# A change to a kernel

A Trainium2 kernel in raw Bass. Each change is traced through the code before it is run; then its result is given, and at the end why.

## The inputs

From the reference program:

~~~python
kernel_name = 'mk_adj_resnorm_d4_adj_r2_0249e4'
~~~

The reference program's inputs, by name, type and shape:

~~~text
x: float32 [8, 1024, 128]
adj: float32 [1024, 1024]
L0_gnn_weight: float32 [128, 128]
L0_gnn_bias: float32 [128]
L1_gnn_q: float32 [128, 128]
L1_gnn_k: float32 [128, 128]
L1_gnn_v: float32 [128, 128]
L2_gnn_g_w: float32 [257]
L2_gnn_g_b: float32 []
L2_gnn_weight: float32 [128, 128]
L2_gnn_bias: float32 [128]
L3_gnn_weight: float32 [3, 1, 128, 128]
L3_gnn_bias: float32 [1, 1, 128]
~~~

## The kernel

This version passes the check below. Parts that the changes do not touch are left out, as marked.

~~~python
import concourse.bass as bass
from concourse import mybir
from contextlib import ExitStack
import numpy as np
F32 = mybir.dt.float32
F16 = mybir.dt.float16
U32 = mybir.dt.uint32
ALU = mybir.AluOpType
ACT = mybir.ActivationFunctionType
AX = mybir.AxisListType
B, N, D = 8, 1024, 128
P = 128
C = N // P
HALF = 512
EPS = 1e-5
NORM_FLOOR = 1e-12
MIN_MAX = 1e-30
POW2_MASK = 0x7F800000
X_UP = 16.0
SUM_UP = 4096.0
SJ_UP = 1024.0
W_DOWN = 1.0 / 32
Q_DOWN = 1.0 / 4
ADJ_UP = 256.0
LAP_UP = 64.0
LO_UP = 2048.0
P_UP = 16.0
Y0_DOWN = 1.0 / 1024
Y2_DOWN = 1.0 / 1024
TANH_CAP = 8.0
ROOT, ARG, SHIFT = 5, 6, 7
LN_ARG = 5
LN_LINKS = 6
WEIGHTS_AT = 3
V_CHUNKS = 4
AVW = 130
RING = 4
AHEAD = 3
class Count:
    def __init__(self, eng, sem, b, per):
        self.eng, self.sem, self.base, self.per, self.n = eng, sem, b * per, per, 0
    def mark(self, ins):
        ins.then_inc(self.sem, 1)
        self.n += 1
    def wait(self):
        self.eng.wait_ge(self.sem, self.base + self.n)
    def link(self, ins):
        self.mark(ins)
        self.wait()
    def end(self):
        assert self.n == self.per, (self.n, self.per)
def adj_resnorm(nc, x, adj, w0, b0, q, k, v, gw, gb, w2, b2, w3, b3, out):
    ctx = ExitStack()
    with ctx:
        def sb(name, shape, dt=F32):
            return ctx.enter_context(nc.sbuf_tensor(name, shape, dt))
        def ps(name, shape):
            return ctx.enter_context(nc.psum_tensor(name, shape, F32))
        def sem(name):
            return ctx.enter_context(nc.semaphore(name))
# ... lines 61 to 68 left out
        w2_sb = sb("w2_sb", [P, D])
# ... lines 70 to 72 left out
        b0_bc, b2_bc, b3_bc, wj_bc, wi_bc = (sb(n_, [P, D]) for n_ in ("b0_bc", "b2_bc", "b3_bc", "wj_bc", "wi_bc"))
        wr_gb = sb("wr_gb", [P, 2])
        wmax, wpow, winv = (sb(n_, [P, 5]) for n_ in ("wmax", "wpow", "winv"))
        coef = sb("coef", [P, 8])
        c_w0, c_tanh, c_v, c_l2, c_u, c_o = (coef[:, j:j + 1] for j in range(6))
# ... lines 78 to 82 left out
        x1 = sb("x1", [P, C, D])
# ... lines 84 to 90 left out
        x2 = sb("x2", [P, C, D])
# ... lines 92 to 95 left out
        sig = sb("sig", [P, C])
        tmp = sb("tmp", [P, C, D])
        xs = sb("xs", [P, 4])
        xb = sb("xb", [P, 2, P])
        r2b = sb("r2b", [P, D])
        x3 = sb("x3", [P, C, D])
# ... lines 102 to 115 left out
        r0 = ps("r0", [P, N])
        r1 = ps("r1", [P, N])
        av = ps("av", [P, 3, HALF])
        m7 = ps("m7", [P, HALF])
        r2 = av[:].rearrange("p a n -> p (a n)")[:, 0:N]
        def cd(ap):
            return ap.rearrange("p (c d) -> p c d", c=C)
        names = ("w_in wq_in x_in ident_ok const_ok qk_t qk_c m_cp m_mm w_max w_sum w_red w_ok wj_c "
# ... lines 124 to 130 left out
        S = {n_: sem(n_) for n_ in names}
        adj_in = [sem(f"adj_in{c}") for c in range(C)]
        block = ctx.enter_context(nc.Block())
        def half(h):
            return slice(h * HALF, (h + 1) * HALF)
        def chunk(c):
            return slice(c * P, (c + 1) * P)
        def half_chunks(h):
            return slice(h * C // 2, (h + 1) * C // 2)
        def is_first(i, n):
            return isinstance(i, int) and i == n
        def iterations(eng, body):
            body(-1, True, False, False, False)
            body(0, True, True, False, False)
            body(1, True, True, True, False)
            body(2, True, True, True, True)
            with eng.Fori(3, B - 1) as i:
                body(i, True, True, True, True)
            body(B - 1, False, True, True, True)
            body(B, False, False, True, True)
            body(B + 1, False, False, False, True)
        x_v = x.rearrange("b (c p) d -> b p c d", p=P)
        @block.sync
        def _(sp):
            sp.dma_start(x0[:], x_v[0]).then_inc(S["x_in"], 16)
            adj_v = adj.rearrange("(c p) m -> c p m", p=P)
            for c in range(C):
                sp.dma_start(adj_rows[:, c, :], adj_v[c]).then_inc(adj_in[c], 16)
            out_v = out.rearrange("b (c p) d -> b p c d", p=P)
            def body(i, nxt, cur, prev, last):
                if nxt and cur:
                    sp.wait_ge(S["e0"], i + 1)
                    sp.dma_start(x0[:], x_v[i + 1]).then_inc(S["x_in"], 16)
                if last:
                    sp.wait_ge(S["ln3_a"], i - 1)
                    sp.dma_start(out_v[i - 2], outb[:]).then_inc(S["stored"], 16)
            iterations(sp, body)
            sp.wait_ge(S["stored"], 16 * B)
        @block.gpsimd
        def _(pool):
            nc.gpsimd.memset(ident[:], 0.0).then_inc(S["ident_ok"], 1)
# ... lines 172 to 175 left out
            pool.wait_ge(S["ident_ok"], 3)
            def inverse_root(dst, src):
                return nc.gpsimd.tensor_tensor(dst, src, minus_half[:], ALU.pow)
            def norm_root(k_, b):
                pool.wait_ge(S[f"ln{k_}"], LN_LINKS * b + LN_ARG)
                inverse_root(small[:, k_, ROOT], small[:, k_, ARG]).then_inc(S[f"ln{k_}_r"], 1)
            def body(i, nxt, cur, prev, last):
                if last:
                    norm_root(3, i - 2)
                if prev:
                    norm_root(2, i - 1)
                if is_first(i, 0):
                    norm_root(1, i)
                if is_first(i, -1):
                    pool.wait_ge(S["deg_ok"], C)
                    inverse_root(dis[:], deg[:]).then_inc(S["dis_ok"], 1)
                if nxt:
                    pool.wait_ge(S["e0_c"], 8 * (i + 2))
                    inverse_root(small[:, 4, ROOT], small[:, 4, ARG]).then_inc(S["norm_r"], 1)
                if nxt:
                    norm_root(0, i + 1)
                if prev and cur:
                    norm_root(1, i)
            iterations(pool, body)
        @block.scalar
        def _(act):
            for dst, src in ((q_sb, q), (k_sb, k)):
                act.dma_start(dst, src).then_inc(S["wq_in"], 16)
            for dst, src in ((w0_sb, w0), (v_sb, v), (w2_sb[:], w2)):
                act.dma_start(dst, src).then_inc(S["w_in"], 16)
            act.dma_start(w3_sb, w3.rearrange("k o c d -> c (k o) d")).then_inc(S["w_in"], 16)
            for dst, src in ((b0_bc[:], b0), (b2_bc[:], b2), (b3_bc[:], b3.rearrange("a b d -> (a b d)")),
                             (wj_bc[:], gw[0:D]), (wi_bc[:], gw[D:2 * D]), (wr_gb[:, 0:1], gw[2 * D:2 * D + 1]),
                             (wr_gb[:, 1:2], gb)):
                act.dma_start(dst, src.partition_broadcast(P)).then_inc(S["w_in"], 16)
            def copy(dst, src, scale=1.0, **more):
                return nc.scalar.activation(dst, src, ACT.Copy, scale=scale, **more)
            def x0_hi(b):
                act.wait_ge(S["x_st"], 5 * (b + 1))
                copy(x0s[:, 0], x0[:], xinv[:]).then_inc(S["x_hi"], 1)
            x0_hi(0)
            for c in range(C):
                act.wait_ge(S["tr"], c + 1)
                src = cd((r0[:], r2)[c % 2])
                copy(a_hi[:, :, chunk(c)], src, ADJ_UP).then_inc(S["adj_hi"], 1)
                copy(adjT[:, :, chunk(c)], src, LO_UP * P_UP).then_inc(S["adj_cp"], 1)
            def lap_hi_part(*rows):
                for c in rows:
                    act.wait_ge(S["lap_st"], 2 * (c + 1))
                    copy(lap[:, 0, c, :], (lap_f, lap_g)[c % 2]).then_inc(S["lap_hi"], 1)
            def norm(k_, b, t, first):
                act.wait_ge(S[f"ln{k_}"], LN_LINKS * (b + 1))
                for j in range(first, C):
                    l_ = nc.scalar.activation(t[:, j], t[:, j], ACT.Identity, scale=small[:, k_, ROOT, j:j + 1],
                                              bias=small[:, k_, SHIFT, j:j + 1])
                l_.then_inc(S[f"ln{k_}_a"], 1)
            def body(i, nxt, cur, prev, last):
                t8 = i * C
                def y2_half(h):
                    act.wait_ge(S["y2_mm"], 2 * (i - 1) + h + 1)
                    if h == 0:
                        act.wait_ge(S["p0_mm"], 2 * (i + 1 if cur or nxt else B))
                    copy(yT[:, 0, half(h)], m7[:], Y2_DOWN).then_inc(S["y2_hi"], 1)
                def y0_half(h):
                    act.wait_ge(S["y0_mm"], 2 * (i + 1) + h + 1)
                    if prev and h == 0:
                        act.wait_ge(S["p2_mm"], i)
                    copy(yT[:, 0, half(h)], r1[:, half(h)], Y0_DOWN).then_inc(S["y0_hi"], 1)
                def copy_x2():
                    act.wait_ge(S["ln1_a"], i + 1)
                    if prev:
                        act.wait_ge(S["y2_mm"], 2 * i)
                    copy(x2s[:, 0], x2[:], X_UP).then_inc(S["x2_hi"], 1)
                def p_hi_part(t):
                    act.wait_ge(S["pm"], t8 + t + 1)
                    if not (is_first(i, 0) and t < RING):
                        act.wait_ge(S["av_mm"], t8 + t - RING + 1)
                    s = t % RING
                    copy(p_hi[:, s], att[:, s], 1.0 / LO_UP).then_inc(S["ph"], 1)
                if cur:
                    for t in range(C):
                        s = t % RING
                        act.wait_ge(S["s_mm"], t8 + t + 1)
                        if not (is_first(i, 0) and t < RING):
                            act.wait_ge(S["pl"], t8 + t - RING + 1)
                        nc.scalar.activation(att[:, s], (r1, r0)[t % 2][:], ACT.Tanh, scale=c_tanh).then_inc(S["th"], 1)
                        act.wait_ge(S["th"], t8 + t + 1)
                        nc.scalar.activation(att[:, s], att[:, s], ACT.Exp, scale=TANH_CAP).then_inc(S["ex"], 1)
# ... lines 264 to 273 left out
                    act.wait_ge(S["y0_mm"], 2 * (i + 1))
                    x0_hi(i + 1)
                if prev:
                    y2_half(1)
                if last:
                    norm(3, i - 2, outb, 0)
                if is_first(i, 0):
                    lap_hi_part(2)
                if nxt:
                    y0_half(0)
                if is_first(i, 0):
                    norm(1, i, x2, 0)
                    copy_x2()
                    lap_hi_part(3, 4)
                if prev:
                    norm(2, i - 1, x3, V_CHUNKS)
                if is_first(i, -1):
                    for c in range(C):
                        copy(junk[:, c * N:(c + 1) * N], adj_rows[:, c, :], accum_out=deg[:, c:c + 1]).then_inc(S["deg_ok"], 1)
                if nxt:
                    y0_half(1)
                if prev:
                    for h in range(2):
                        act.wait_ge(S["x3t_mm"], 2 * (i - 1) + h + 1)
                        if last and h == 0:
                            act.wait_ge(S["o_mm"], i - 1)
                        copy(xq[:, 0, half(h)], r0[:, half(h)], X_UP).then_inc(S["x3t_hi"], 1)
                    for h in range(2):
                        act.wait_ge(S["r_mm"], 2 * (i - 1) + h + 1)
                        copy(gr[:, 0, half(h)], r2[:, half(h)], W_DOWN).then_inc(S["r_hi"], 1)
                    act.wait_ge(S["p_mm"], i)
                    if last:
                        act.wait_ge(S["q_lo"], 2 * (i - 1))
                    if is_first(i, 1):
                        act.wait_ge(S["lap_st"], 2 * C)
                    copy(pq[:], cd(r0[:]), W_DOWN * Q_DOWN).then_inc(S["p_cp"], 1)
                def q_hi(h):
                    act.wait_ge(S["q_ok"], 2 * (i - 1) + h + 1)
                    if h == 0:
                        act.wait_ge(S["u_mm"], i)
                    copy(cd(xq[:, 0])[:, half_chunks(h)], pq[:, half_chunks(h)]).then_inc(S["q_hi"], 1)
                if prev:
                    q_hi(0)
# ... lines 317 to 330 left out
                if nxt:
# ... lines 332 to 338 left out
                    for h in range(2):
                        act.wait_ge(S["v_mm"], 2 * (i + 1) + h + 1)
                        if cur and h == 0:
                            act.wait_ge(S["av_mm"], C * (i + 1))
                        copy(vhi[:, half_chunks(h), 0:D], cd(r1[:])[:, half_chunks(h)], W_DOWN).then_inc(S["v_hi"], 1)
                    act.wait_ge(S["v_hi"], 2 * (i + 2))
                    copy(vhs[:, :, 0:D], vhi[:, :, 0:D], 1.0 / LO_UP).then_inc(S["v_s"], 1)
# ... lines 346 to 349 left out
        def _(dve):
            tt = nc.vector.tensor_tensor
            ts = nc.vector.tensor_scalar
            stt = nc.vector.scalar_tensor_tensor
            def row(ap, n=C):
                return ap.unsqueeze(1).to_broadcast([P, n, D])
            def chunk_stats(k_, src, chunks=range(C)):
                for j in chunks:
                    l_ = nc.vector.bn_stats(stats[:, k_, j].rearrange("p a k -> p (a k)"), src[:, j])
                return l_
            def ln_stats(k_, b, src):
                chunk_stats(k_, src).then_inc(S[f"ln{k_}"], 1)
            def ln_arg(k_, b):
                ch = Count(dve, S[f"ln{k_}"], b, LN_ARG)
                ch.base, ch.n = LN_LINKS * b, 1
                ch.wait()
                st, sm = stats[:, k_], small[:, k_]
                me, mo = st[:, :, 0, 1], st[:, :, 1, 1]
# ... lines 368 to 374 left out
                ch.end()
            def ln_begin(k_, b, src):
                ln_stats(k_, b, src)
                ln_arg(k_, b)
            def ln_shift(k_, b):
                dve.wait_ge(S[f"ln{k_}_r"], b + 1)
                sm = small[:, k_]
                tt(sm[:, SHIFT], sm[:, 4], sm[:, ROOT], ALU.mult).then_inc(S[f"ln{k_}"], 1)
            def ln_norm(k_, b, t):
                dve.wait_ge(S[f"ln{k_}"], LN_LINKS * (b + 1))
                sm = small[:, k_]
                for j in range(V_CHUNKS):
                    l_ = ts(t[:, j], t[:, j], sm[:, ROOT, j:j + 1], sm[:, SHIFT, j:j + 1], ALU.mult, ALU.add)
                l_.then_inc(S[f"ln{k_}_v"], 1)
            nc.vector.memset(ones[:], 1.0)
            nc.vector.memset(one_sj[:, :, 0:1], 1.0)
            nc.vector.memset(vhi[:, :, D:D + 1], 1.0)
            nc.vector.memset(vhs[:, :, D:D + 1], 1.0 / LO_UP).then_inc(S["const_ok"], 1)
            def x0_max(b):
                dve.wait_ge(S["x_in"], 16 * (b + 1))
                nc.vector.tensor_reduce(xmax[:], x0[:].rearrange("p c d -> p (c d)"), AX.X, ALU.max,
                                        apply_absolute_value=True).then_inc(S["x_max"], 1)
            def x0_scale_read(b):
                dve.wait_ge(S["x_sum"], b + 1)
                ts(xpow[:], m7[:, 4:5], MIN_MAX, None, ALU.max).then_inc(S["x_st"], 1)
            def x0_scales(b):
                ch = Count(dve, S["x_st"], b, 5)
                ch.n = 1
                ch.wait()
                ch.link(ts(xpow[:].bitcast(U32), xpow[:].bitcast(U32), POW2_MASK, None, ALU.bitwise_and))
                ch.link(nc.vector.reciprocal(xinv[:], xpow[:]))
                ch.mark(ts(c_y0[:], xpow[:], 1.0 / SUM_UP, None, ALU.mult))
                ch.mark(ts(xinv[:], xinv[:], SUM_UP, None, ALU.mult))
                ch.end()
            def x0_lo(b):
                dve.wait_ge(S["x_hi"], b + 1)
                stt(x0s[:, 1], x0[:], xinv[:], x0s[:, 0], ALU.mult, ALU.subtract).then_inc(S["x_lo"], 1)
            x0_max(0)
            dve.wait_ge(S["qk_t"], 1)
            nc.vector.tensor_copy(qT, m7[:, 0:P])
            nc.vector.tensor_copy(kT, m7[:, P:2 * P]).then_inc(S["qk_c"], 1)
            dve.wait_ge(S["m_mm"], 1)
            nc.vector.tensor_copy(m_sb, m7[:, 2 * P:3 * P]).then_inc(S["m_cp"], 1)
            x0_scale_read(0)
            x0_scales(0)
            x0_lo(0)
            def weights_max():
                dve.wait_ge(S["w_in"], 16 * 11)
                tt(w3c[:, 2], w3_sb[:, 0], w3_sb[:, 2], ALU.subtract)
                nc.vector.tensor_copy(w3c[:, 0], w3_sb[:, 2])
                nc.vector.tensor_copy(w3c[:, 1], w3_sb[:, 1]).then_inc(S["m_cp"], 1)
                dve.wait_ge(S["m_cp"], 2)
                for j, w in enumerate((w0_sb, m_sb, v_sb, w2_sb[:], w3c.rearrange("p k d -> p (k d)"))):
                    nc.vector.tensor_reduce(wmax[:, j:j + 1], w, AX.X, ALU.max,
                                            apply_absolute_value=True).then_inc(S["w_max"], 1)
            def weights():
                ch = Count(dve, S["wj_c"], 0, 6)
# ... lines 432 to 472 left out
            def lap_row(*rows):
                for c in rows:
                    f = (lap_f, lap_g)[c % 2]
                    if c >= 2:
                        dve.wait_ge(S["lap_lo"], c - 1)
                    stt(f, adjT[:, c, :], dis[:, c:c + 1], dis_bc, ALU.mult, ALU.mult).then_inc(S["lap_st"], 1)
                    dve.wait_ge(S["lap_st"], 2 * c + 1)
                    stt(f[:, chunk(c)], ident[:], LAP_UP, f[:, chunk(c)], ALU.mult, ALU.add).then_inc(S["lap_st"], 1)
            def lap_lo_part(*rows):
                for c in rows:
                    dve.wait_ge(S["lap_hi"], c + 1)
                    tt(lap[:, 1, c, :], (lap_f, lap_g)[c % 2], lap[:, 0, c, :], ALU.subtract).then_inc(S["lap_lo"], 1)
            def body(i, nxt, cur, prev, last):
                t8 = i * C
                def split_lo(dst, src, scale, hi, name, count):
                    dve.wait_ge(S[name + "_hi"], count)
                    stt(dst, src, scale, hi, ALU.mult, ALU.subtract).then_inc(S[name + "_lo"], 1)
                def mask(t):
                    dve.wait_ge(S["ex"], t8 + t + 1)
                    s = t % RING
                    tt(att[:, s], att[:, s], adjT[:, t, :], ALU.mult).then_inc(S["pm"], 1)
                def p_lo_part(t):
                    dve.wait_ge(S["ph"], t8 + t + 1)
                    s = t % RING
                    stt(p_lo[:, s], p_hi[:, s], -LO_UP, att[:, s], ALU.mult, ALU.add).then_inc(S["pl"], 1)
                def y2_half(h):
                    split_lo(yT[:, 1, half(h)], m7[:], Y2_DOWN, yT[:, 0, half(h)], "y2", 2 * (i - 1) + h + 1)
                def sums_read():
                    dve.wait_ge(S["xx_mm"], i)
                    nc.vector.tensor_copy(xs[:, 0:3], m7[:, 0:3]).then_inc(S["xb_c"], 1)
                def sums():
                    ch = Count(dve, S["xb_c"], i - 1, 2)
                    ch.n = 1
                    ch.wait()
                    ts(xb[:, 0], xs[:, 0:1].to_broadcast([P, P]), 1.0 / X_UP, None, ALU.mult)
                    ch.link(tt(xs[:, 3:4], xs[:, 1:2], xs[:, 2:3], ALU.add))
                    ch.end()
                    ts(xb[:, 1], xs[:, 3:4].to_broadcast([P, P]), wjp[:, 3:4], None, ALU.mult).then_inc(S["xb_ok"], 1)
                if cur:
                    sj_ch = Count(dve, S["sj_c"], i, 5)
                def sj_step(step):
                    ch = sj_ch
                    if step == 0:
                        dve.wait_ge(S["ln1_a"], i + 1)
                        ch.link(tt(tmp[:], x2[:], row(wj_bc[:]), ALU.mult))
                    if step == 1:
                        ch.link(nc.vector.tensor_reduce(sj[:], tmp[:], AX.X, ALU.add))
                        nc.vector.tensor_copy(one_sj[:, :, 1], sj[:])
                    if step == 2:
                        ch.link(tt(tmp[:], x2[:], row(wi_bc[:]), ALU.mult))
                        tt(one_sj[:, :, 2], sj[:], one_sj[:, :, 1], ALU.subtract)
                    if step == 3:
                        ch.link(nc.vector.tensor_reduce(sig[:], tmp[:], AX.X, ALU.add))
                        ch.link(ts(sig[:], sig[:], wr_gb[:, 1:2], None, ALU.add))
                        ch.end()
                        dve.wait_ge(S["x2_hi"], i + 1)
                        stt(x2s[:, 1], x2[:], X_UP, x2s[:, 0], ALU.mult, ALU.subtract).then_inc(S["e1b"], 1)
                def relu_residual():
                    dve.wait_ge(S["fa"], i - 1)
                    if not is_first(i, 2):
                        dve.wait_ge(S["stored"], 16 * (i - 2))
                    stt(outb[:], u[:], 0.0, x3[:], ALU.max, ALU.add).then_inc(S["f_c"], 1)
                def finish_norm():
                    dve.wait_ge(S["f_c"], i - 1)
                    ln_begin(3, i - 2, outb)
                if nxt and cur:
                    x0_max(i + 1)
                if last:
                    dve.wait_ge(S["o_mm"], i - 1)
                    stt(u[:], cd(r0[:]), c_o, u[:], ALU.mult, ALU.add).then_inc(S["fa"], 1)
                if prev:
                    sums_read()
                if nxt and cur:
                    x0_scale_read(i + 1)
                if cur:
                    mask(0)
                if prev:
                    sums()
                if nxt and cur:
                    x0_scales(i + 1)
                if cur:
                    for t in range(1, C):
                        mask(t)
                        p_lo_part(t - 1)
                        if t == 3 and last:
                            relu_residual()
                        if t == 7 and last:
                            finish_norm()
                        if t == 5 and prev:
                            y2_half(0)
                        if is_first(i, 1) and t in (2, 3, 4):
                            lap_lo_part(t + 3)
                        if is_first(i, 1) and t in (1, 2, 3):
                            lap_row(t + 4)
                    p_lo_part(C - 1)
                    if nxt:
                        x0_lo(i + 1)
                    if last:
                        ln_shift(3, i - 2)
                else:
                    if last:
                        relu_residual()
                        finish_norm()
                        ln_shift(3, i - 2)
                    if prev:
                        y2_half(0)
                def y0_half(h):
                    split_lo(yT[:, 1, half(h)], r1[:, half(h)], Y0_DOWN, yT[:, 0, half(h)], "y0", 2 * (i + 1) + h + 1)
                if prev:
                    y2_half(1)
                    ch = Count(dve, S["l2_c"], i - 1, 3)
                    dve.wait_ge(S["rr_mm"], i)
                    tt(r2b[:], m7[:, P:2 * P], b2_bc[:], ALU.add)
                    for j in range(C):
                        l_ = stt(x3[:, j], m7[:, 0:P], sig[:, j:j + 1], x2[:, j], ALU.mult, ALU.add)
                    ch.link(l_)
                    ch.link(tt(x3[:], x3[:], row(r2b[:]), ALU.add))
                    dve.wait_ge(S["p2_mm"], i)
                    ch.link(stt(x3[:], cd(r0[:]), c_l2, x3[:], ALU.mult, ALU.add))
                    ch.end()
                    ln_begin(2, i - 1, x3)
                if cur:
                    ch = Count(dve, S["e1a_c"], i, 2)
                    dve.wait_ge(S["av_mm"], C * (i + 1))
                    for k_ in range(3):
                        w = min(3, C - 3 * k_)
                        l_ = nc.vector.reciprocal(rsum[:, 3 * k_:3 * k_ + w], av[:, k_, D:D + AVW * (w - 1) + 1:AVW])
                    ch.link(l_)
                    ch.link(ts(rinv[:], rsum[:, 0:C], c_v, None, ALU.mult))
                    ch.end()
                    if prev and nxt:
                        y0_half(0)
                    for j in range(C):
                        o = (j % 3) * AVW
                        l_ = stt(x2[:, j], av[:, j // 3, o:o + D], rinv[:, j:j + 1], x1[:, j], ALU.mult, ALU.add)
                        if prev and j == C // 2:
                            ln_shift(2, i - 1)
                    l_.then_inc(S["e1a"], 1)
                elif prev:
                    ln_shift(2, i - 1)
                if prev:
                    ln_norm(2, i - 1, x3)
                if is_first(i, 0):
                    dve.wait_ge(S["e1a"], i + 1)
                    ln_begin(1, i, x2)
                    y0_half(0)
                    lap_row(3)
                    ln_shift(1, i)
                    lap_lo_part(2)
                    lap_row(4)
                if nxt and not cur:
                    y0_half(0)
                if nxt:
                    c_y = small[:, 4, 2, 0:1]
                    ch = Count(dve, S["e0_c"], i + 1, 8)
                    ch.link(ts(c_y, c_y0[:], c_w0, None, ALU.mult))
                    def y_half(h):
                        hc = half_chunks(h)
                        dve.wait_ge(S["p0_mm"], 2 * (i + 1) + h + 1)
                        return stt(x1[:, hc], cd(r1[:])[:, hc], c_y, row(b0_bc[:], C // 2), ALU.mult, ALU.add)
                    y0_half(1)
                    ch.link(y_half(0))
                    chunk_stats(4, x1, range(C // 2))
                if prev:
                    for h in range(2):
                        split_lo(xq[:, 1, half(h)], r0[:, half(h)], X_UP, xq[:, 0, half(h)], "x3t", 2 * (i - 1) + h + 1)
                def r_half(h):
                    split_lo(gr[:, 1, half(h)], r2[:, half(h)], W_DOWN, gr[:, 0, half(h)], "r", 2 * (i - 1) + h + 1)
                def u_part():
                    dve.wait_ge(S["u_mm"], i)
                    stt(u[:], cd(r2), c_u, row(b3_bc[:]), ALU.mult, ALU.add).then_inc(S["u_ok"], 1)
                def q_part(h):
                    hc = half_chunks(h)
                    dve.wait_ge(S["t_mm"], 2 * (i - 1) + h + 1)
                    dve.wait_ge(S["p_cp"], i)
                    stt(pq[:, hc], cd(r0[:])[:, hc], 2.0 * Q_DOWN / LAP_UP, pq[:, hc], ALU.mult, ALU.add).then_inc(S["q_ok"], 1)
                def q_lo(h):
                    hc = half_chunks(h)
                    dve.wait_ge(S["q_hi"], 2 * (i - 1) + h + 1)
                    tt(cd(xq[:, 1])[:, hc], pq[:, hc], cd(xq[:, 0])[:, hc], ALU.subtract).then_inc(S["q_lo"], 1)
                if nxt:
                    ch.link(y_half(1))
                    if prev:
                        r_half(0)
                        r_half(1)
                    ch.link(chunk_stats(4, x1, range(C // 2, C)))
                    ch.link(tt(pair[:], stats[:, 4, :, :, 1], stats[:, 4, :, :, 1], ALU.mult))
                    ch.link(stt(pair[:], pair[:], D / 2.0, stats[:, 4, :, :, 2], ALU.mult, ALU.add))
                    ch.link(tt(small[:, 4, 0], pair[:, :, 0], pair[:, :, 1], ALU.add))
                    ch.mark(ts(small[:, 4, ARG], small[:, 4, 0], NORM_FLOOR * NORM_FLOOR, None, ALU.max))
                    ch.end()
                elif prev:
                    r_half(0)
                    r_half(1)
# ... lines 667 to 689 left out
                if is_first(i, -1):
                    dve.wait_ge(S["dbc_mm"], 1)
                    ts(dis_bc, r0[:], -LAP_UP / (LO_UP * P_UP), None, ALU.mult).then_inc(S["diag_ok"], 1)
                    dve.wait_ge(S["diag_ok"], 2)
                if prev:
# ... lines 695 to 707 left out
                def x1t_half(h):
                    split_lo(x1T[:, 1, half(h)], r1[:, half(h)], X_UP, x1T[:, 0, half(h)], "x1t", 2 * (i + 1) + h + 1)
# ... lines 710 to 739 left out
        def _(pe):
# ... lines 741 to 743 left out
            nc.tensor.transpose(m7[:, 0:P], q_sb, ident[:])
            nc.tensor.transpose(m7[:, P:2 * P], k_sb, ident[:]).then_inc(S["qk_t"], 1)
            pe.wait_ge(S["qk_c"], 1)
            pe.wait_ge(S["x_max"], 1)
            pe.wait_ge(S["const_ok"], 1)
            mm(m7[:, 4:5], ones[:], xmax[:], start=True, stop=True).then_inc(S["x_sum"], 1)
            mm(m7[:, 2 * P:3 * P], qT, kT, start=True, stop=True).then_inc(S["m_mm"], 1)
            def split_product(dst, s_hi, s_lo, m_hi, m_lo, start, stop):
                mm(dst, s_hi, m_hi, start=start, stop=False, skip_group_check=True)
                mm(dst, s_hi, m_lo, start=False, stop=False, skip_group_check=True)
                return mm(dst, s_lo, m_hi, start=False, stop=stop, skip_group_check=True)
            def transpose_half(dst, src, h):
                for j in range(h * C // 2, (h + 1) * C // 2):
                    l_ = nc.tensor.transpose(dst[:, chunk(j)], src[:, j], ident[:])
                return l_
            def project_half(dst, srcT, w_hi, w_lo, h):
                for j in range(h * C // 2, (h + 1) * C // 2):
                    l_ = split_product(dst[:, chunk(j)], srcT[:, 0, chunk(j)], srcT[:, 1, chunk(j)], w_hi, w_lo, True, True)
                return l_
            def project(dst, srcT, w_hi, w_lo):
                project_half(dst, srcT, w_hi, w_lo, 0)
                return project_half(dst, srcT, w_hi, w_lo, 1)
            def apply_laplacian(dst, src, first, last_):
                for j in range(first, last_):
                    for m in range(C):
                        l_ = split_product(dst[:, chunk(j)], lap[:, 0, m, chunk(j)], lap[:, 1, m, chunk(j)],
                                           src[:, 0, chunk(m)], src[:, 1, chunk(m)], m == 0, m == C - 1)
                return l_
# ... lines 772 to 784 left out
            for c in range(C):
# ... lines 786 to 792 left out
                if c == WEIGHTS_AT:
                    pe.wait_ge(S["m_cp"], 1)
                    pe.wait_ge(S["x_st"], 1)
                    pe.wait_ge(S["w_max"], 5)
                    mm(m7[:, 3 * P:3 * P + 5], ones[:], wmax[:], start=True, stop=True).then_inc(S["w_sum"], 1)
                if c >= C - 3:
                    if c == C - 3:
# ... lines 800 to 804 left out
            def body(i, nxt, cur, prev, last):
                t8 = i * C
                def scores(t):
                    if t == 0:
                        pe.wait_ge(S["v_lo"], 2 * (i + 1))
                    elif t == 1:
                        if last:
                            pe.wait_ge(S["fa"], i - 1)
                    else:
                        pe.wait_ge(S["th"], t8 + t - 1)
                    dst = (r1, r0)[t % 2]
                    for h in range(2):
                        l_ = split_product(dst[:, half(h)], x1T[:, 0, chunk(t)], x1T[:, 1, chunk(t)],
                                           gr[:, 0, half(h)], gr[:, 1, half(h)], True, True)
                    l_.then_inc(S["s_mm"], 1)
                def attend(t):
                    pe.wait_ge(S["pl"], t8 + t + 1)
                    if t == 0 and not is_first(i, 0):
                        pe.wait_ge(S["e1a"], i)
                    s = t % RING
                    for j in range(C):
                        o = (j % 3) * AVW
                        acc = av[:, j // 3, o:o + D + 1]
                        mm(acc, p_hi[:, s, chunk(j)], vhi[:, t, 0:D + 1], start=(t == 0 and j % 3 == 0), stop=False,
                           skip_group_check=True)
                        mm(acc[:, 0:D], p_hi[:, s, chunk(j)], vlo[:, t, :], start=False, stop=False, skip_group_check=True)
                        l_ = mm(acc, p_lo[:, s, chunk(j)], vhs[:, t, 0:D + 1], start=False, stop=(t == C - 1),
                                skip_group_check=True)
                    l_.then_inc(S["av_mm"], 1)
                def adj_x2(part):
                    h, m0 = part // 4, 2 * (part % 4)
                    if part == 0:
                        pe.wait_ge(S["xb_c"], 2 * i - 1)
                        if nxt and cur:
                            pe.wait_ge(S["x_st"], 5 * (i + 1) + 1)
                    if part == 4:
                        pe.wait_ge(S["y2_lo"], 2 * i - 1)
                    for m in range(m0, m0 + 2):
                        l_ = split_product(m7[:], x2s[:, 0, m], x2s[:, 1, m], a_hi[:, m, half(h)], a_lo[:, m, half(h)],
                                           m == 0, m == C - 1)
                    if part % 4 == 3:
                        l_.then_inc(S["y2_mm"], 1)
                def sums():
                    pe.wait_ge(S["e1b"], i)
                    if last:
                        pe.wait_ge(S["ln2_v"], i - 1)
                    for j in range(C):
                        mm(m7[:, 0:3], x2s[:, 0, j], one_sj[:, j], start=(j == 0), stop=False, skip_group_check=True)
                        l_ = mm(m7[:, 0:2], x2s[:, 1, j], one_sj[:, j, 0:2], start=False, stop=(j == C - 1),
                                skip_group_check=True)
                    l_.then_inc(S["xx_mm"], 1)
                if cur:
                    scores(0)
                if nxt and cur:
                    if last:
                        pe.wait_ge(S["ln2_v"], i - 1)
                    pe.wait_ge(S["x_max"], i + 2)
                    mm(m7[:, 4:5], ones[:], xmax[:], start=True, stop=True).then_inc(S["x_sum"], 1)
                if prev:
                    sums()
                if cur:
                    scores(1)
                    scores(2)
                if prev:
                    adj_x2(0)
                for t in range(AHEAD, C):
                    if cur:
                        scores(t)
                    if prev and t == AHEAD:
                        adj_x2(1)
                    if cur:
                        attend(t - AHEAD)
                    if prev and AHEAD < t < C - 2:
                        adj_x2(t - AHEAD + 1)
                if prev:
                    adj_x2(C - AHEAD - 1)
                for t in range(C - AHEAD, C):
                    if cur:
                        attend(t)
                    if prev and t == C - AHEAD:
                        for part in range(t, C):
                            adj_x2(part)
                if prev:
                    pe.wait_ge(S["y2_lo"], 2 * i)
                    pe.wait_ge(S["xb_ok"], i)
                    mm(m7[:, 0:P], xb[:, 0], w2_sb[:], start=True, stop=True)
                    mm(m7[:, P:2 * P], xb[:, 1], w2_sb[:], start=True, stop=True).then_inc(S["rr_mm"], 1)
                    if cur:
                        pe.wait_ge(S["th"], t8 + C)
                    elif last:
                        pe.wait_ge(S["fa"], i - 1)
                    project(r0, yT, w2s[:, 0], w2s[:, 1]).then_inc(S["p2_mm"], 1)
                if nxt:
                    if cur:
                        pe.wait_ge(S["th"], t8 + C - 1)
                        pe.wait_ge(S["x_lo"], i + 2)
                        adj_x0(0)
                    adj_x0(1)
                def layer0_half(h):
                    pe.wait_ge(S["y0_lo"], 2 * (i + 1) + h + 1)
                    project_half(r1, yT, w0s[:, 0], w0s[:, 1], h).then_inc(S["p0_mm"], 1)
# ... lines 906 to 909 left out
                if prev:
                    pe.wait_ge(S["ln2_v"], i)
                    transpose_half(r0, x3, 0).then_inc(S["x3t_mm"], 1)
                    pe.wait_ge(S["ln2_a"], i)
                    transpose_half(r0, x3, 1).then_inc(S["x3t_mm"], 1)
                if nxt:
                    layer0_half(1)
                if prev:
                    if cur:
                        pe.wait_ge(S["e1a"], i + 1)
                    for h in range(2):
                        pe.wait_ge(S["x3t_lo"], 2 * (i - 1) + h + 1)
                        project_half(r2, xq, w3s[:, 0, 0], w3s[:, 0, 1], h).then_inc(S["r_mm"], 1)
                    project(r0, xq, w3s[:, 1, 0], w3s[:, 1, 1]).then_inc(S["p_mm"], 1)
                    pe.wait_ge(S["r_lo"], 2 * i - 1)
                    project_half(r2, xq, w3s[:, 2, 0], w3s[:, 2, 1], 0)
# ... lines 926 to 928 left out
                    if is_first(i, 1):
                        pe.wait_ge(S["lap_lo"], C)
                    apply_laplacian(r0, gr, 0, C // 2).then_inc(S["t_mm"], 1)
                    apply_laplacian(r0, gr, C // 2, C - 1)
                if is_first(i, -1):
# ... lines 934 to 937 left out
                if nxt:
                    pe.wait_ge(S["ln0_v"], i + 2)
                    transpose_half(r1, x1, 0).then_inc(S["x1t_mm"], 1)
                    pe.wait_ge(S["ln0_a"], i + 2)
                    transpose_half(r1, x1, 1).then_inc(S["x1t_mm"], 1)
                if prev:
                    apply_laplacian(r0, gr, C - 1, C).then_inc(S["t_mm"], 1)
                if nxt:
                    if prev:
                        pe.wait_ge(S["u_ok"], i)
                    for h in range(2):
                        pe.wait_ge(S["x1t_lo"], 2 * (i + 1) + h + 1)
                        split_product(r2[:, half(h)], ms[:, 0], ms[:, 1], x1T[:, 0, half(h)], x1T[:, 1, half(h)],
                                      True, True).then_inc(S["g_mm"], 1)
                    for h in range(2):
                        project_half(r1, x1T, vs[:, 0], vs[:, 1], h).then_inc(S["v_mm"], 1)
                if prev:
                    pe.wait_ge(S["q_lo"], 2 * i)
                    apply_laplacian(r0, xq, 0, C).then_inc(S["o_mm"], 1)
            iterations(pe, body)
_INS = ["x", "adj", "L0_gnn_weight", "L0_gnn_bias", "L1_gnn_q", "L1_gnn_k", "L1_gnn_v", "L2_gnn_g_w", "L2_gnn_g_b",
        "L2_gnn_weight", "L2_gnn_bias", "L3_gnn_weight", "L3_gnn_bias"]
def kernel(**inputs):
# ... lines 961 to 966 left out
    for name in _INS:
# ... lines 968 to 971 left out
        args.append(nc.dram_tensor(f"in_{name}", a.shape, _mybir.dt.from_np(a.dtype), kind="ExternalInput").ap())
    args.append(nc.dram_tensor("out_0", (B, N, D), _mybir.dt.float32, kind="ExternalOutput").ap())
# ... lines 974 to 977 left out
~~~

## The check

Each version is built for the chip and then run in the instruction-level simulator with its race detector on. The run must end, and the outputs must be finite and agree with the reference within bounds. A version can fail by a data race, a semaphore race, a deadlock, NaN or inf, wrong values, a read of memory that it has not written, or a refusal by the build. The simulator fills memory that was never written with NaN and refuses most reads of bytes that still belong to an earlier tile.

## Change 1, to the kernel above

~~~diff
--- before.py
+++ after.py
@@ -31,6 +31,7 @@
 ROOT, ARG, SHIFT = 5, 6, 7
 LN_ARG = 5
 LN_LINKS = 6
+L2_LINKS = 4
 WEIGHTS_AT = 3
 V_CHUNKS = 4
 AVW = 130
@@ -156,6 +157,11 @@
             adj_v = adj.rearrange("(c p) m -> c p m", p=P)
             for c in range(C):
                 sp.dma_start(adj_rows[:, c, :], adj_v[c]).then_inc(adj_in[c], 16)
+                if c == 1:
+                    for dst, src in ((b0_bc[:], b0), (b2_bc[:], b2), (b3_bc[:], b3.rearrange("a b d -> (a b d)")),
+                                     (wj_bc[:], gw[0:D]), (wi_bc[:], gw[D:2 * D]),
+                                     (wr_gb[:, 0:1], gw[2 * D:2 * D + 1]), (wr_gb[:, 1:2], gb)):
+                        sp.dma_start(dst, src.partition_broadcast(P)).then_inc(S["w_in"], 16)
             out_v = out.rearrange("b (c p) d -> b p c d", p=P)
             def body(i, nxt, cur, prev, last):
                 if nxt and cur:
@@ -204,10 +210,6 @@
             for dst, src in ((w0_sb, w0), (v_sb, v), (w2_sb[:], w2)):
                 act.dma_start(dst, src).then_inc(S["w_in"], 16)
             act.dma_start(w3_sb, w3.rearrange("k o c d -> c (k o) d")).then_inc(S["w_in"], 16)
-            for dst, src in ((b0_bc[:], b0), (b2_bc[:], b2), (b3_bc[:], b3.rearrange("a b d -> (a b d)")),
-                             (wj_bc[:], gw[0:D]), (wi_bc[:], gw[D:2 * D]), (wr_gb[:, 0:1], gw[2 * D:2 * D + 1]),
-                             (wr_gb[:, 1:2], gb)):
-                act.dma_start(dst, src.partition_broadcast(P)).then_inc(S["w_in"], 16)
             def copy(dst, src, scale=1.0, **more):
                 return nc.scalar.activation(dst, src, ACT.Copy, scale=scale, **more)
             def x0_hi(b):
@@ -283,8 +285,6 @@
                     y0_half(0)
                 if is_first(i, 0):
                     norm(1, i, x2, 0)
-                    copy_x2()
-                    lap_hi_part(3, 4)
                 if prev:
                     norm(2, i - 1, x3, V_CHUNKS)
                 if is_first(i, -1):
@@ -292,6 +292,9 @@
                         copy(junk[:, c * N:(c + 1) * N], adj_rows[:, c, :], accum_out=deg[:, c:c + 1]).then_inc(S["deg_ok"], 1)
                 if nxt:
                     y0_half(1)
+                if is_first(i, 0):
+                    lap_hi_part(3, 4)
+                    copy_x2()
                 if prev:
                     for h in range(2):
                         act.wait_ge(S["x3t_mm"], 2 * (i - 1) + h + 1)
@@ -508,6 +511,22 @@
                     ch.link(tt(xs[:, 3:4], xs[:, 1:2], xs[:, 2:3], ALU.add))
                     ch.end()
                     ts(xb[:, 1], xs[:, 3:4].to_broadcast([P, P]), wjp[:, 3:4], None, ALU.mult).then_inc(S["xb_ok"], 1)
+                if prev:
+                    l2_ch = Count(dve, S["l2_c"], i - 1, L2_LINKS)
+                def l2_read():
+                    dve.wait_ge(S["rr_mm"], i)
+                    nc.vector.tensor_copy(tmp[:, 0], m7[:, 0:P])
+                    l2_ch.mark(tt(r2b[:], m7[:, P:2 * P], b2_bc[:], ALU.add))
+                def l2_rank_one():
+                    l2_ch.wait()
+                    if last:
+                        dve.wait_ge(S["f_c"], i - 1)
+                    for j in range(C):
+                        l_ = stt(x3[:, j], tmp[:, 0], sig[:, j:j + 1], x2[:, j], ALU.mult, ALU.add)
+                    l2_ch.mark(l_)
+                def l2_row():
+                    l2_ch.wait()
+                    l2_ch.link(tt(x3[:], x3[:], row(r2b[:]), ALU.add))
                 if cur:
                     sj_ch = Count(dve, S["sj_c"], i, 5)
                 def sj_step(step):
@@ -544,16 +563,22 @@
                     sums_read()
                 if nxt and cur:
                     x0_scale_read(i + 1)
+                if prev:
+                    sums()
                 if cur:
                     mask(0)
-                if prev:
-                    sums()
                 if nxt and cur:
                     x0_scales(i + 1)
                 if cur:
                     for t in range(1, C):
                         mask(t)
+                        if prev and t == 1:
+                            l2_read()
                         p_lo_part(t - 1)
+                        if prev and t == 4:
+                            l2_rank_one()
+                        if prev and t == 6:
+                            l2_row()
                         if t == 3 and last:
                             relu_residual()
                         if t == 7 and last:
@@ -570,26 +595,23 @@
                     if last:
                         ln_shift(3, i - 2)
                 else:
+                    if prev:
+                        l2_read()
                     if last:
                         relu_residual()
                         finish_norm()
                         ln_shift(3, i - 2)
                     if prev:
                         y2_half(0)
+                        l2_rank_one()
+                        l2_row()
                 def y0_half(h):
                     split_lo(yT[:, 1, half(h)], r1[:, half(h)], Y0_DOWN, yT[:, 0, half(h)], "y0", 2 * (i + 1) + h + 1)
                 if prev:
                     y2_half(1)
-                    ch = Count(dve, S["l2_c"], i - 1, 3)
-                    dve.wait_ge(S["rr_mm"], i)
-                    tt(r2b[:], m7[:, P:2 * P], b2_bc[:], ALU.add)
-                    for j in range(C):
-                        l_ = stt(x3[:, j], m7[:, 0:P], sig[:, j:j + 1], x2[:, j], ALU.mult, ALU.add)
-                    ch.link(l_)
-                    ch.link(tt(x3[:], x3[:], row(r2b[:]), ALU.add))
                     dve.wait_ge(S["p2_mm"], i)
-                    ch.link(stt(x3[:], cd(r0[:]), c_l2, x3[:], ALU.mult, ALU.add))
-                    ch.end()
+                    l2_ch.link(stt(x3[:], cd(r0[:]), c_l2, x3[:], ALU.mult, ALU.add))
+                    l2_ch.end()
                     ln_begin(2, i - 1, x3)
                 if cur:
                     ch = Count(dve, S["e1a_c"], i, 2)
@@ -616,8 +638,8 @@
                     dve.wait_ge(S["e1a"], i + 1)
                     ln_begin(1, i, x2)
                     y0_half(0)
+                    ln_shift(1, i)
                     lap_row(3)
-                    ln_shift(1, i)
                     lap_lo_part(2)
                     lap_row(4)
                 if nxt and not cur:
@@ -632,7 +654,6 @@
                         return stt(x1[:, hc], cd(r1[:])[:, hc], c_y, row(b0_bc[:], C // 2), ALU.mult, ALU.add)
                     y0_half(1)
                     ch.link(y_half(0))
-                    chunk_stats(4, x1, range(C // 2))
                 if prev:
                     for h in range(2):
                         split_lo(xq[:, 1, half(h)], r0[:, half(h)], X_UP, xq[:, 0, half(h)], "x3t", 2 * (i - 1) + h + 1)
@@ -651,6 +672,7 @@
                     dve.wait_ge(S["q_hi"], 2 * (i - 1) + h + 1)
                     tt(cd(xq[:, 1])[:, hc], pq[:, hc], cd(xq[:, 0])[:, hc], ALU.subtract).then_inc(S["q_lo"], 1)
                 if nxt:
+                    chunk_stats(4, x1, range(C // 2))
                     ch.link(y_half(1))
                     if prev:
                         r_half(0)
@@ -834,9 +856,7 @@
                 def adj_x2(part):
                     h, m0 = part // 4, 2 * (part % 4)
                     if part == 0:
-                        pe.wait_ge(S["xb_c"], 2 * i - 1)
-                        if nxt and cur:
-                            pe.wait_ge(S["x_st"], 5 * (i + 1) + 1)
+                        pe.wait_ge(S["l2_c"], L2_LINKS * (i - 1) + 1)
                     if part == 4:
                         pe.wait_ge(S["y2_lo"], 2 * i - 1)
                     for m in range(m0, m0 + 2):
@@ -847,30 +867,38 @@
                 def sums():
                     pe.wait_ge(S["e1b"], i)
                     if last:
-                        pe.wait_ge(S["ln2_v"], i - 1)
+                        pe.wait_ge(S["y2_lo"], 2 * (i - 1))
                     for j in range(C):
                         mm(m7[:, 0:3], x2s[:, 0, j], one_sj[:, j], start=(j == 0), stop=False, skip_group_check=True)
                         l_ = mm(m7[:, 0:2], x2s[:, 1, j], one_sj[:, j, 0:2], start=False, stop=(j == C - 1),
                                 skip_group_check=True)
                     l_.then_inc(S["xx_mm"], 1)
+                late = is_first(i, 0) or is_first(i, 1)
                 if cur:
                     scores(0)
+                    scores(1)
+                if late:
+                    scores(2)
                 if nxt and cur:
                     if last:
-                        pe.wait_ge(S["ln2_v"], i - 1)
+                        pe.wait_ge(S["y2_lo"], 2 * (i - 1))
                     pe.wait_ge(S["x_max"], i + 2)
                     mm(m7[:, 4:5], ones[:], xmax[:], start=True, stop=True).then_inc(S["x_sum"], 1)
                 if prev:
                     sums()
-                if cur:
-                    scores(1)
+                if cur and not late:
                     scores(2)
                 if prev:
-                    adj_x2(0)
+                    pe.wait_ge(S["xb_ok"], i)
+                    if nxt and cur:
+                        pe.wait_ge(S["x_st"], 5 * (i + 1) + 1)
+                    mm(m7[:, 0:P], xb[:, 0], w2_sb[:], start=True, stop=True)
+                    mm(m7[:, P:2 * P], xb[:, 1], w2_sb[:], start=True, stop=True).then_inc(S["rr_mm"], 1)
                 for t in range(AHEAD, C):
                     if cur:
                         scores(t)
                     if prev and t == AHEAD:
+                        adj_x2(0)
                         adj_x2(1)
                     if cur:
                         attend(t - AHEAD)
@@ -886,9 +914,6 @@
                             adj_x2(part)
                 if prev:
                     pe.wait_ge(S["y2_lo"], 2 * i)
-                    pe.wait_ge(S["xb_ok"], i)
-                    mm(m7[:, 0:P], xb[:, 0], w2_sb[:], start=True, stop=True)
-                    mm(m7[:, P:2 * P], xb[:, 1], w2_sb[:], start=True, stop=True).then_inc(S["rr_mm"], 1)
                     if cur:
                         pe.wait_ge(S["th"], t8 + C)
                     elif last:
~~~

### Trace

1. Hunks in order.
- `L2_LINKS = 4` is added.
- Seven broadcast loads move from the ACT queue to SP, after `c == 1`, still incrementing `w_in`.
- ACT at i=0: `copy_x2` and `lap_hi_part(3, 4)` move behind `y0_half(1)`, in swapped order.
- DVE: `l2_read`, `l2_rank_one` and `l2_row` are new; they touch m7, `tmp[:,0]`, `r2b`, `x3` and `l2_c`.
- DVE: `sums()` goes before `mask(0)`; the L2 pieces go to t=1, 4, 6, or into the `else`; the old block shrinks.
- DVE at i=0: `ln_shift(1, i)` goes before `lap_row(3)`. `chunk_stats(4, ...)` of the first half moves later.
- PE: `adj_x2(0)` waits on `l2_c`; `sums` and the x_sum matmul wait on `y2_lo` instead of `ln2_v`; `scores(1)` (and `scores(2)` for i=0, 1) move forward; the two `xb` products move before the AHEAD loop.

2. Does `w_in` still count right? ACT issues w0, v, w2 and w3, which is 4; SP issues 7. The total is 11, and `dve.wait_ge(S["w_in"], 16 * 11)` is the full sum, so no mix of partial increments can meet it. The Trainium skill's DMA page says only the full count means landed, and the wait asks for exactly that.

3. ACT at i=0. `lap_hi_part(3, 4)` needs `lap_st` 8 and 10. DVE runs `ln_shift`, `lap_row(3)`, `lap_lo_part(2)`, `lap_row(4)`, and only then `y0_half(1)`. `lap_lo_part(2)` needs `lap_hi` 3, given by `lap_hi_part(2)` ahead of ACT's `y0_half(0)`. `lap_row(4)` needs `lap_lo` 3, just given. ACT's `norm(1)` needs `ln1` 6 from `ln_shift`, which needs Pool's `norm_root(1, 0)`; Pool issues that before its `e0_c` wait. ACT's `y0_half(1)` needs `y0_mm` 4 from `adj_x0(1)` (adj_x0's body is left out). No cycle appears among these. `copy_x2` still waits `ln1_a`, and its reader waits `x2_hi`.

4. `l2_c` arithmetic. `l2_read` marks 1, `l2_rank_one` marks 2, `l2_row` links 3 and the `c_l2` stt links 4. `l2_ch.end()` compares 4 with 4. Base is 4(i-1): 0 at i=1, 4 at i=2, 28 at i=8. PE waits 4(i-1)+1, i.e. 1, 5, 29, which is the mark on the `r2b` add. The copy of `m7[:, 0:P]` precedes that add on VectorE, whose queue is strict FIFO per the Trainium skill's PSUM page, so both m7 reads are covered. All DVE L2 calls occur under `prev`, where `l2_ch` exists; i=B takes the `else`, which calls all three.

5. m7 hand-offs in body i.
- x_sum writes column 4 and `sums` columns 0:3. For i >= 2 both wait `y2_lo` 2(i-1): 2 at i=2, 14 at i=8, the last split of the preceding body. Each split waited `y2_hi`, so ACT's read is done too.
- Was `ln2_v` needed for the old rank-one read? That read is now `l2_read`, ahead of that body's `adj_x2`.
- The `xb` products overwrite columns 0:256. `xb_ok` follows `sums_read`; `x_st >= 5(i+1)+1` covers column 4 when `nxt and cur`. With no x_sum at i=7 or 8, no second wait is due.
- `adj_x2(0)` then overwrites the bank behind `l2_c`.
Every overwrite has its wait.

6. Can the new order deadlock? Middle body, i=4:
- PE: scores 0 and 1 (`fa` 3 comes from DVE's first stt, after `o_mm` of the preceding body), x_sum, sums, scores(2) on `th`, then `xb_ok`, `x_st`, products, scores(3), adj_x2(0).
- DVE: x0_max, fa, sums_read on `xx_mm`, x0_scale_read on `x_sum`, sums, mask(0), x0_scales, mask(1), l2_read on `rr_mm`.
Nothing DVE does before `xb_ok` needs more than scores(1) and sums. mask(1) needs `ex` of t=1, from scores(1). p_lo and att's ring lag as before.
At i=1, scores(2) precedes sums and waits `th` 9; ACT's tanh 0 needs only scores(0) and `pl` 5 from body 0. At i=B, DVE runs sums, then l2_read, and PE's adj_x2(0) follows. ACT's p_hi placement (lines 264–273) is left out, but p_hi(0) would wait on mask(0), which is reachable. No cycle is visible.

7. Does advancing scores(1) at i=0 lose a guard on r0? It used to follow `x_max` 2. DVE reads r0 for `dis_bc` in body -1. `scores(0)` waits `v_lo` 2; the v_lo line is left out, though by its layer it comes after that read in body -1, and PE issues scores(1) after that wait. At i=1, tanh 7 of body 0 reads r0; ACT's `v_hi` copies come later on the same queue, and `v_lo` follows them. At i >= 2 `fa` guards r0.

8. Early writes to x3 and tmp.
- x3 at t=4: `relu_residual` reads the old x3 at t=3, and `l2_rank_one` waits `f_c` i-1 (at i=2: 1, just produced). In the `else` relu also precedes.
- PE's transposes of the old x3 are covered because DVE's x3t splits waited `x3t_hi`, which waited `x3t_mm`.
- `sig` and `x2` still hold batch i-1; `x2` is rewritten only after `av_mm`.
- `tmp[:,0]` was last read by the sj_step(3) reduce, which is linked; sj_step(0) of body i comes after `l2_row` has waited for its readers.
- `lap_f` and `lap_g` are defined in left-out lines. `l2_rank_one` at i=1, t=4 precedes `lap_lo_part(7)`, so a view over x3 there would matter; no printed line shows one.

9. RAW inside the new code: `l2_rank_one` waits on `l2_c` before reading tmp; `l2_row` waits on the rank-one stts; the last stt follows a link. `xs[:, 3:4]` is linked before `xb[:, 1]` reads it. Operands are legal: VectorE reads one PSUM tensor in each m7 instruction.

10. `chunk_stats` of the first half follows the linked `y_half(0)`. Its results are read by `pair` after a later link on the second half, and the e0_c count is unchanged at 8. `xb` is rewritten only after the previous body's `rr_mm`.

11. Weighing: no fault was followed to a failure. The riskiest access is `adj_x2(0)` overwriting m7 after the early products, closed by `pe.wait_ge(S["l2_c"], L2_LINKS * (i - 1) + 1)`. The residue is the unseen buffer views and ACT lines. The forecast is a pass.

Verdict before the run: it passes the check (chance of passing: 77 in 100).

### Result

The version passed the check.

## Why change 1 passed

A near version failed with a data race:

~~~text
RaceCondition: Single-core race (core 0)
WRITE(x3) without proper synchronization with prior op READ(x3) which is DVE instruction #431, but this WRITE is only synchronized with DVE instructions through #429.
Prior Instruction I-1703 : DVE TensorScalarPtr wait:S[fa]>=1 out=[dt.float32@outb_set:[[1024, 128], [1, 1024]]] in=[dt.float32@u_set:[[1024, 128], [1, 1024]], 0, dt.float32@x3_set:[[1024, 128], [1, 1024]]] op0=AluOpType.max reverse0=False op1=AluOpType.add reverse1=False apply_transpose=False is_tensor_scalar_addr=False is_scalar_tensor_tensor=True is_tensor_tensor_scan=False negate_second_output=False  update:S[f_c]++1
[cut]
~~~

From that version to this one:

~~~diff
--- before.py
+++ after.py
@@ -520,4 +520,6 @@
                 def l2_rank_one():
                     l2_ch.wait()
+                    if last:
+                        dve.wait_ge(S["f_c"], i - 1)
                     for j in range(C):
                         l_ = stt(x3[:, j], tmp[:, 0], sig[:, j:j + 1], x2[:, j], ALU.mult, ALU.add)
~~~

The easiest place to break was the write of `x3` in `l2_rank_one`, now moved up to t == 4. At t == 3, `relu_residual` reads the old `x3` and increments `f_c`. Formerly the L2 block wrote `x3` after the whole t loop, so `finish_norm` at t == 7 had already executed `dve.wait_ge(S["f_c"], i - 1)`. At t == 4 that wait still lies ahead, so the version carries its own: `if last: dve.wait_ge(S["f_c"], i - 1)`.

The near version lacks only these two lines. Its message names the prior read, I-1703, with `wait:S[fa]>=1`, output `outb_set`, input `x3_set` and update `S[f_c]++1`: `relu_residual` at i = 2. The write is likely the first stt of `l2_rank_one`; its id is cut off. Coverage through #429 is likely mask(3): `p_lo_part(3)` waits `ph`, which follows `pm` of that mask. The relu, #431, comes later and has only `f_c`.

The rule comes from the message: on one engine too, a write over an earlier read needs synchronization that covers the read, a wait or an explicit drain. The Trainium skill calls VectorE's queue strict FIFO; the checker does not accept that order alone here. In the `else` branch `finish_norm` precedes `l2_rank_one`, so the pair is covered there. Harm of the near version on a chip: not run.

The trace in hindsight. The forecast was right. Step 8 decided it: it set the read at t=3 against the write at t=4 and closed the pair with `f_c` i-1, which is 1 at i=2, matching I-1703. Step 11 ranks the m7 overwrite as riskiest; the near run failed on `x3` instead. Recounted and holding: `w_in` 4 + 7 = 11, `l2_c` waits 1, 5, 29, `y2_lo` 2 and 14, `th` 9, `pl` 5.

Steps resting on left-out lines include 3 (adj_x0, and the `lap_row`, `lap_hi_part` and `lap_lo_part` calls of body -1), 6 (p_hi placement), 7 (`v_lo`), 8 (`lap_f`, `lap_g`, placement of the `sj_step` calls). The pass settles, for the simulator only, that these hide no reported race or deadlock.

To carry over. When a write in a raw Bass kernel is moved earlier on its own engine, list the waits it used to come after, and check that each earlier read of the buffer is still covered by a semaphore wait, or for that engine's own reads by a wait or an explicit drain, ahead of the new place.
